# A change to a kernel

A Trainium2 kernel in raw Bass. Each change is traced through the code before it is run; then its result is given, and at the end why.

## The inputs

From the reference program:

~~~python
kernel_name = 'mk_seq_postln_d1_jaxref_r8_2b4ec6'
~~~

The reference program's inputs, by name, type and shape:

~~~text
L0_attn_hidden_states: float32 [8, 1024, 128]
L0_attn_q_w: float32 [1024, 128]
L0_attn_k_w: float32 [256, 128]
L0_attn_v_w: float32 [256, 128]
L0_attn_o_w: float32 [128, 1024]
L0_attn_dw_r: float32 [128, 1, 7]
L0_attn_pw_r: float32 [128, 128]
L0_attn_dw_i: float32 [128, 1, 7]
L0_attn_pw_i: float32 [128, 128]
L0_attn_gate_w: float32 [128, 128]
L0_attn_alpha_raw: float32 [1]
L0_ffn_centroid: float32 [8, 128]
L0_ffn_Wg: float32 [8, 128, 342]
L0_ffn_bg: float32 [8, 342]
L0_ffn_W1: float32 [8, 128, 342]
L0_ffn_b1: float32 [8, 342]
L0_ffn_W2: float32 [8, 342, 128]
L0_ffn_b2: float32 [8, 128]
~~~

## The kernel

This version passes the check below. Parts that the changes do not touch are left out, as marked.

~~~python
from contextlib import ExitStack
import numpy as np
import concourse.bass as bass
from concourse import mybir
P = 128
B, SEQ, D = 8, 1024, 128
C = 64
NC = SEQ // C
FR, FI = C // 2 + 1, C // 2
LOW = 4
HR, HI = FR - LOW, FI - LOW
KS = 7
NH, NKV, HD = 16, 4, 64
NHP = NH // 2
TB = SEQ // P
NT = B * TB
LT = NC * LOW
E, HF, TOPK = 8, 342, 2
HG = HF // 3
NPAIR = E * (E - 1) // 2
EPS = 1e-5
ROW = 144
# ... lines 23 to 35 stand in the diff
U32 = mybir.dt.uint32
I32 = mybir.dt.int32
ALU = mybir.AluOpType
ACT = mybir.ActivationFunctionType
AX = mybir.AxisListType.X
BIG = 3.0e38
MAGIC = 0x5F3759DF
# ... lines 43 to 48 left out
def constants():
    n = np.arange(C)
    parts = {}
# ... lines 52 to 84 left out
    parts = {"ident": np.eye(P)}
# ... lines 86 to 94 left out
    parts["unit"] = np.tile(np.arange(UPAD), (P, 1))
# ... lines 96 to 101 left out
    cols, at = {}, 0
# ... lines 103 to 105 left out
    return np.concatenate(list(parts.values()), axis=1).astype(np.float32), cols
def program(nc, x, qw, kw, vw, ow, dwr, pwr, dwi, pwi, gw, alpha, cent, Wg, bg, W1, b1, W2, b2, cst1, cst2, out):
    c1, c2 = packed(constants())[1], packed(resident_constants())[1]
    n1, n2 = cst1.shape[1], cst2.shape[1]
    rows_dram = nc.dram_tensor("rows_dram", (NT * P, RD), F32).ap()
    rows_t = rows_dram.rearrange("(b j p) d -> b p j d", p=P, j=TB)
    x_t = x.rearrange("b (j p) d -> b p j d", p=P)
    ctx = ExitStack()
    with ctx:
        def sb(name, shape, dt=F32):
            return ctx.enter_context(nc.sbuf_tensor(name, shape, dt))
        ps = ctx.enter_context(nc.psum_tensor("ps", [P, 8, 512], F32))
        cr = sb("cr", [P, n2])
        ident = cr[:, c2["ident"][0]:c2["ident"][1]]
        wts = sb("wts", [P, E, WE], F32R)
        lg = sb("lg", [P, NT, E])
        sq = sb("sq", [P, NT])
        cn = sb("cn", [P, E])
# ... lines 124 to 131 stand in the diff
    ps, cr, ident, wts = (g[k] for k in ("ps", "cr", "ident", "wts"))
    lg, sq, cn, rows_t, x_t, c1 = (g[k] for k in ("lg", "sq", "cn", "rows_t", "x_t", "c1"))
    ctx = ExitStack()
    with ctx:
        def sb(name, shape, dt=F32):
            return ctx.enter_context(nc.sbuf_tensor(name, shape, dt))
# ... lines 138 to 152 left out
        ones = sb("ones", [P, P])
# ... lines 154 to 161 left out
        XR, XI = XF[:, :, 0:FR], XF[:, :, FR:C]
        XL = sb("XL", [P, 2, 2, LT])
        YR = sb("YR", [P, NC, HR])
        YI = sb("YI", [P, NC, HI])
        G = sb("G", [P, 2, TB, C])
        QB = sb("QB", [P, 2, NHP, 2, LT])
        kT = sb("kT", [P, NKV, 2, LT])
        VB = sb("VB", [P, 2, NKV, 2, HD])
# ... lines 170 to 178 left out
        OT = sb("OT", [P, NKV, 2, 2, LT])
        AL = sb("AL", [P, D])
        VT = sb("VT", [P, TB, 2, C])
        Vs = sb("Vs", [P, TB, D])
        x1T = sb("x1T", [P, TB, P])
        bn = sb("bn", [P, TB, 6])
        mv = sb("mv", [P, TB, 2])
        vh = sb("vh", [P, TB])
        y0 = sb("y0", [P, TB])
        ya = sb("ya", [P, TB])
        yb = sb("yb", [P, TB])
        c15 = sb("c15", [P, TB])
        c0 = sb("c0", [P, TB])
# ... lines 192 to 197 stand in the diff
        raw3 = x1T[:, :, :].rearrange("p a b -> p (a b)")
        s = {k: sem("p1_" + k) for k in (
            "const_in", "late_in", "top_two", "raw_in", "raw3_in", "x_in", "xres_in", "w_in", "rows_out", "prep_mm", "prep_cp", "prep_cst", "prep_al", "dw_in",
# ... lines 201 to 207 stand in the diff
        preps = []
        qr = raw.rearrange("p (j d) -> p j d", j=8)
        owr = raw2.rearrange("p (k h a e) -> p k h a e", k=NKV, a=2, h=2)
        kvr = raw3.rearrange("p (j d) -> p j d", j=8)
        for j in range(8):
            preps.append((qr[:, j, :], P))
        for j in range(8):
            preps.append((raw2[:, j * P:(j + 1) * P], P))
        for j in range(8):
            preps.append((kvr[0:E if j == 7 else P, j, :], E if j == 7 else P))
        def steps(eng, step):
            step(0, True, False, False)
            step(1, True, True, False)
            step(2, True, True, True)
            with eng.Fori(3, B) as s_:
                step(s_, True, True, True)
            step(B, False, True, True)
            step(B + 1, False, False, True)
        block = ctx.enter_context(nc.Block())
        @block.sync
        def _(sp):
# ... lines 229 to 240 left out
            def step(t, X, Y, T):
                if X:
                    sp.wait_ge(s["dft_done"], 2 * t)
                    sp.dma_start(xt[:, :, :], x_t[bass.ds(t, 1), :, :, :].rearrange("b p j d -> p (b j) d")).then_inc(s["x_in"], 16)
                    if Y:
                        sp.wait_ge(s["whi_done"], 2 * t)
                        sp.wait_ge(s["wlo_done"], 2 * t)
                    else:
                        sp.wait_ge(s["st_zero"], 1)
                    e = bass.ds(t, 1)
                    sp.dma_start(st[:, 0:HF], g["Wg"][e, :, :].rearrange("a d h -> d (a h)")).then_inc(s["w_in"], 16)
# ... lines 252 to 257 stand in the diff
                if Y:
                    if T:
                        sp.wait_ge(s["x1_done"], TB * (t - 1))
                    sp.dma_start(xres[:, :, :], x_t[bass.ds(t - 1, 1), :, :, :].rearrange("b p j d -> p (b j) d")).then_inc(s["xres_in"], 16)
            steps(sp, step)
            sp.wait_ge(s["rows_out"], 16 * B)
        @block.tensor
        def _(pe):
# ... lines 266 to 276 left out
                def turned(h):
                    pe.wait_ge(s["x1t_ev"], 2 * (t - 2) + h)
                    for j in range(4):
                        mm = pe.transpose(ps[:, 7, j * P:(j + 1) * P], x1s[:, 4 * h + j, :], ident)
                    mm.then_inc(s["t_done"], 1)
# ... lines 282 to 389 left out
        def _(act):
# ... lines 391 to 415 left out
            def step(t, X, Y, T):
                def turned(h):
                    act.wait_ge(s["t_done"], 2 * (t - 2) + h + 1)
                    act.wait_ge(s["r_done"], t - 2)
                    nc.scalar.activation(x1T[:, 4 * h:4 * h + 4, :].rearrange("p j m -> p (j m)"), ps[:, 7, :], ACT.Copy).then_inc(s["x1t_ev"], 1)
# ... lines 421 to 479 left out
                if X:
                    for i, (y, n) in enumerate(((YR, HR), (YI, HI))):
# ... lines 482 to 484 left out
                        nc.scalar.activation(G[:, i, :, 0:2 * n], y[:, :, :].rearrange("p (j c) f -> p j (c f)", c=2), ACT.Gelu).then_inc(s["gelu_done"], 1)
                if T:
                    act.wait_ge(s["x1_done"], TB * (t - 1))
# ... lines 488 to 494 stand in the diff
                                         ACT.Copy).then_inc(s["whi_done"], 1)
                    act.wait_ge(s["xln_done"], t + 1)
                    nc.scalar.activation(gtan[:, :], ps[:, 6, P:P + NC], ACT.Tanh, scale=0.5 / C).then_inc(s["tan_done"], 1)
# ... lines 498 to 500 left out
                    nc.scalar.activation(gate[:, :], gtan[:, :], ACT.Copy, bias=0.5, scale=0.5).then_inc(s["gate_done"], 1)
# ... lines 502 to 509 left out
        def _(dve):
# ... lines 511 to 542 left out
            def step(t, X, Y, T):
# ... lines 544 to 602 left out
                    dve.sem_inc(s["bn_seen"], 1)
# ... lines 604 to 612 left out
                if T and not Y:
                    dve.wait_ge(s["lg_ev"], B - 1)
                    dve.wait_ge(s["sq_done"], TB * (B - 1))
                    links = [0]
# ... lines 617 to 621 left out
                if T:
                    dve.wait_ge(s["r_done"], t - 1)
                    v.tensor_copy(lg[:, bass.ds((t - 2) * TB, TB), :].rearrange("p j e -> p (j e)"), ps[:, 7, 0:TB * E]).then_inc(s["lg_ev"], 1)
            steps(dve, step)
        @block.gpsimd
        def _(pool):
            v = nc.gpsimd
            v.memset(c0[:, :], 0.0)
            v.memset(c15[:, :], 1.5).then_inc(s["c15_done"], 1)
# ... lines 631 to 636 stand in the diff
                            pool.wait_ge(s["pt_done"], 2 * t)
                        v.tensor_tensor(Pb[:, i, :, :], Sb[:, i, :, :], rs[:, i, :].unsqueeze(2).broadcast_to((P, NHP, LT)), ALU.mult).then_inc(s["pn_done"], 1)
                if Y:
                    pool.wait_ge(s["seed_done"], 4 * t)
                    for n in range(3):
                        v.tensor_tensor(ya[:, :], y0[:, :], y0[:, :], ALU.mult).then_inc(s["newton"], 1)
                        pool.wait_ge(s["newton"], 13 * (t - 1) + 4 * n + 1)
                        v.tensor_tensor(yb[:, :], ya[:, :], vh[:, :], ALU.mult).then_inc(s["newton"], 1)
                        pool.wait_ge(s["newton"], 13 * (t - 1) + 4 * n + 2)
                        v.tensor_tensor(yb[:, :], c15[:, :], yb[:, :], ALU.subtract).then_inc(s["newton"], 1)
                        pool.wait_ge(s["newton"], 13 * (t - 1) + 4 * n + 3)
                        ins = v.tensor_tensor(y0[:, :], y0[:, :], yb[:, :], ALU.mult).then_inc(s["newton"], 1)
                        pool.wait_ge(s["newton"], 13 * (t - 1) + 4 * n + 4)
                    v.tensor_tensor(ya[:, :], mv[:, :, 0], y0[:, :], ALU.mult).then_inc(s["newton"], 1)
                    pool.wait_ge(s["newton"], 13 * t)
                    v.tensor_tensor(nmr[:, :], c0[:, :], ya[:, :], ALU.subtract).then_inc(s["rstd_done"], 1)
                if X:
                    pool.wait_ge(s["whi_done"], 2 * (t + 1))
                    e = bass.ds(t, 1)
                    v.tensor_tensor(wts[:, e, 2 * HF:4 * HF].rearrange("p a h -> p (a h)"), st[:, 0:2 * HF],
                                    wts[:, e, 0:2 * HF].rearrange("p a h -> p (a h)").bitcast(F32), ALU.subtract).then_inc(s["wlo_done"], 1)
                    w2 = wts[0:HG + 1, e, W2:WE].rearrange("p a (k w d) -> p (a k) w d", k=3, w=2)
# ... lines 659 to 668 stand in the diff
    rev = g["cr"][:, g["c2"]["rev"][0]:g["c2"]["rev"][1]]
    def part(a):
        return a[:, lo:hi, :]
    def over_e(a):
        return a[:, lo:hi].unsqueeze(2).broadcast_to((P, hi - lo, E))
    def over_t(a):
        return a.unsqueeze(1).broadcast_to((P, hi - lo, E))
# ... lines 676 to 678 left out
    for m, oh in ((m1, oh1), (m2, oh2)):
        link(v.tensor_reduce(m[:, lo:hi], part(dist), AX, ALU.max))
        link(v.tensor_tensor(part(eq), part(dist), over_e(m), ALU.is_equal))
        link(v.tensor_tensor(part(eq), part(eq), over_t(rev), ALU.mult))
        link(v.tensor_reduce(km[:, lo:hi], part(eq), AX, ALU.max))
        link(v.tensor_tensor(part(oh), part(eq), over_e(km), ALU.is_equal))
# ... lines 685 to 691 stand in the diff
    assert NP * NT == 4 * QUARTER and QUARTER <= 512
    with ExitStack() as ctx:
        def sb(name, shape, dt=F32):
            return ctx.enter_context(nc.sbuf_tensor(name, shape, dt))
        def sem(name):
            return ctx.enter_context(nc.semaphore("rt_" + name))
        def con(name, rows=P):
# ... lines 699 to 701 left out
        s1, s2, df, ew, dn, w1, w2 = (sb("r_" + n, [P, NT]) for n in ("s1", "s2", "df", "ew", "dn", "w1", "w2"))
        maskT = sb("maskT", [P, E, NT], BF16)
        OH = sb("OH", [P, NP * NT], BF16)
# ... lines 705 to 708 left out
        zb = sb("zb", [P, P], BF16)
# ... lines 710 to 732 left out
        ut = sb("ut", [1, UPAD])
        parts = nc.dram_tensor("bias_parts", (2, E, 2 * HF), F32R).ap()
# ... lines 735 to 737 left out
        s_bin, s_bsplit, s_bout = (sem(n) for n in ("bias_in", "bias_split", "bias_out"))
        s_one, s_hi, s_hip, s_hit = (sem(n) for n in ("set", "high", "high_place", "high_tile"))
# ... lines 740 to 744 left out
        def _(dve):
# ... lines 746 to 814 left out
                v.tensor_scalar(uhot[:, e, :], con("unit", NT), upos[:, e:e + 1], None, ALU.is_equal)
            v.tensor_copy(ulhs[:, :, 0], con("part", NT).broadcast_to((NT, E)))
            v.tensor_copy(ulhs[:, :, 1], con("ev", NT))
            v.tensor_scalar(ulhs[:, :, 2], con("ev", NT), -float(E), None, ALU.add).then_inc(s_u, 1)
            for c in range(4):
                part = slice(c * NT // 4, (c + 1) * NT // 4)
                shape = (P, NT // 4, P)
                v.tensor_tensor(hieq[:, part, :], iob[:, 0:NT].unsqueeze(1).broadcast_to((P, NT // 4, NT)),
                                hif[:, part].unsqueeze(2).broadcast_to((P, NT // 4, NT)), ALU.is_equal).then_inc(s_hi, 1)
                v.tensor_tensor(lohot[:, part, :], iob[:, :].unsqueeze(1).broadcast_to(shape),
# ... lines 825 to 842 stand in the diff
        @block.scalar
        def _(act):
            act.wait_ge(s_w, 1)
# ... lines 846 to 849 left out
            for c in range(4):
                part = slice(c * NT // 4, (c + 1) * NT // 4)
                act.wait_ge(s_hi, c + 1)
                nc.scalar.activation(hihot[:, part, 0, :], hieq[:, part, :], ACT.Copy, scale=con("part")).then_inc(s_hip, 1)
        @block.gpsimd
        def _(pool):
# ... lines 856 to 865 stand in the diff
            v.tensor_tensor(blo[:, :], braw[:, :], bhi[:, :].bitcast(F32), ALU.subtract).then_inc(s_bsplit, 1)
            for k, part in enumerate((bhi, blo)):
# ... lines 868 to 880 stand in the diff
            pe.wait_ge(s_oh, 1)
            for w, b in ((trimb, 0), (onesb, 4)):
                for c in range(4):
                    mm = pe.matmul(ps[:, b + c, 0:QUARTER], w[:, :], OH[:, c * QUARTER:(c + 1) * QUARTER], start=True, stop=True)
                mm.then_inc(s_mm, 1)
            pe.wait_ge(s_pr, 1)
            pe.transpose(ps[0:NP, 4, 0:NT], pr[:, :], ident[0:NT, 0:NT]).then_inc(s_prc, 1)
# ... lines 888 to 892 left out
            for f, b in enumerate((4, 5, 7)):
                for e in range(E):
                    mm = pe.matmul(ps[0:1, b, 0:UPAD], ulhs[:, e, f:f + 1], uhot[:, e, :], start=(e == 0), stop=(e == E - 1))
# ... lines 896 to 903 left out
            pe.matmul(ps[:, 0, 0:2 * NT], zb[:, :], zb[:, :], start=False, stop=True).then_inc(s_inv, 1)
        @block.sync
        def _(sp):
            sp.dma_start(braw[:, 0:HF], g["bg"]).then_inc(s_bin, 16)
            sp.dma_start(braw[:, HF:], g["b1"]).then_inc(s_bin, 16)
            sp.wait_ge(s_we, 1)
# ... lines 910 to 1186 stand in the diff
_OUTS = [((B, SEQ, D), "float32")]
def kernel(**inputs):
    import concourse.bacc as _bacc
# ... lines 1190 to 1192 left out
    for name in _INS:
        a = np.ascontiguousarray(inputs[name])
        arrays[f"in_{name}_dram"] = a
        args.append(nc.dram_tensor(f"in_{name}_dram", a.shape, mybir.dt.from_np(a.dtype), kind="ExternalInput").ap())
    for name, a in (("tables", packed(constants())[0]), ("resident_tables", packed(resident_constants())[0])):
        arrays[name] = a
        args.append(nc.dram_tensor(name, a.shape, F32, kind="ExternalInput").ap())
    for i, (shape, dtype) in enumerate(_OUTS):
        args.append(nc.dram_tensor(f"out_{i}_dram", shape, mybir.dt.from_np(np.dtype(dtype)), kind="ExternalOutput").ap())
# ... lines 1202 to 1204 left out
~~~

## The check

Each version is built for the chip and then run in the instruction-level simulator with its race detector on. The run must end, and the outputs must be finite and agree with the reference within bounds. A version can fail by a data race, a semaphore race, a deadlock, NaN or inf, wrong values, a read of memory that it has not written, or a refusal by the build. The simulator fills memory that was never written with NaN and refuses most reads of bytes that still belong to an earlier tile. The race detector takes semaphore waits and drains, with what follows from them, as order. Queue order serves between TensorE's matmuls and transposes, except in the row-tile case below; on another engine it does not order a compute instruction's write after an earlier compute instruction's read, whatever the distance. It also counts as data races, when nothing orders them, two engines on one PSUM bank and 32-partition quadrant, reads included; two matmuls from different row tiles of one tiling mode into one bank and quadrant; and two Pool instructions in which different Q7 cores both read or both write the same 16 partitions, the cores being counted from each operand's start partition. A wait on an engine's compute instruction covers its earlier compute instructions. Most reads of SBUF or PSUM bytes last written under another tensor's name are refused, padding included.

## Change 1, to the kernel above

~~~diff
--- before.py
+++ after.py
@@ -23,13 +23,10 @@
 RD = D + E
 UNITS = TOPK * NT + NPAIR - 1
 ITER = (UNITS + 1) // 2
-LAGF = ITER - NT
+SETTLE = ITER - NT
 UPAD = 2 * ITER
 WE = 4 * HF + 6 * D
 W2 = 4 * HF
-FL = LAGF + 10
-STEPS = NT + FL + 2
-BODY = 8
 F32 = mybir.dt.float32
 F32R = mybir.dt.float32r
 BF16 = mybir.dt.bfloat16
@@ -124,8 +121,7 @@
         dist, eq, oh1, oh2 = (sb(k, [P, NT, E]) for k in ("dist", "eq", "oh1", "oh2"))
         m1, m2, km = (sb("r_" + k, [P, NT]) for k in ("m1", "m2", "km"))
         idx = sb("idx", [P, NT], U32)
-        steptab = sb("steptab", [1, STEPS, 8], I32)
-        petab = sb("petab", [1, STEPS + 1, 8], I32)
+        steptab = sb("steptab", [1, ITER, 8], I32)
         phase1(nc, locals())
         phase2(nc, locals())
 def phase1(nc, g):
@@ -192,6 +188,7 @@
         nmr = sb("nmr", [P, TB])
         xsq = sb("xsq", [P, TB, D])
         st = sb("st", [P, 2 * HF + 3 * D])
+        stl = sb("stl", [P, 2 * HF])
         st2 = st[0:HG + 1, 2 * HF:2 * HF + 3 * D].rearrange("p (k d) -> p k d", k=3)
         raw = VT[:, :, :, :].rearrange("p a i b -> p (a i b)")
         raw2 = Vs[:, :, :].rearrange("p a b -> p (a b)")
@@ -201,7 +198,7 @@
             "dft_done", "proj_done", "s_done", "pt_done", "ot_done", "a_done", "vt_done", "pw_done",
             "z_done", "t_done", "r_done", "xln_done",
             "xr_ev", "q_ev", "k_ev", "v_ev", "gelu_done", "pt_ev", "ot_ev", "exp_done", "vs_ev", "gate_done", "tan_done",
-            "x1t_ev", "whi_done", "xln_ev", "st_zero",
+            "x1t_ev", "whi_done", "wsub_done", "xln_ev", "st_zero",
             "xl_done", "conv", "conv_done", "max_done", "sub_done", "sum_done", "rec_done", "al_done", "vg_done", "zs_done",
             "bn_done", "bn_seen", "mv_done", "seed_done", "x1_done", "lg_ev", "sq_done", "wlo_done",
             "pn_done", "c15_done", "newton", "rstd_done")}
@@ -252,6 +249,9 @@
                     sp.dma_start(st[:, HF:2 * HF], g["W1"][e, :, :].rearrange("a d h -> d (a h)")).then_inc(s["w_in"], 16)
                     sp.dma_start(st2[0:HG, :, :], g["W2"][e, :, :].rearrange("a (k p) d -> p (a k) d", p=HG)).then_inc(s["w_in"], 16)
                     sp.dma_start(st2[HG:HG + 1, 0, :], g["b2"][e, :]).then_inc(s["w_in"], 16)
+                    for w, a in enumerate((g["Wg"], g["W1"])):
+                        last = a[e, D - 1:D, :].rearrange("a d h -> (a d) h").broadcast_to((P, HF))
+                        sp.dma_start(stl[:, w * HF:(w + 1) * HF], last).then_inc(s["w_in"], 16)
                 if T:
                     sp.wait_ge(s["x1_done"], TB * (t - 1))
                     sp.dma_start(rows_t[bass.ds(t - 2, 1), :, :, 0:D].rearrange("b p j d -> p (b j) d"), x1s[:, :, :]).then_inc(s["rows_out"], 16)
@@ -488,7 +488,7 @@
                     for j in range(TB):
                         nc.scalar.activation(xsq[:, j, :], x1s[:, j, :], ACT.Square, accum_out=sq[:, bass.ds((t - 2) * TB + j, 1)]).then_inc(s["sq_done"], 1)
                 if X:
-                    act.wait_ge(s["w_in"], 64 * (t + 1))
+                    act.wait_ge(s["wsub_done"], t + 1)
                     e = bass.ds(t, 1)
                     nc.scalar.activation(wts[:, e, 0:2 * HF].rearrange("p a h -> p (a h)"), st[:, 0:2 * HF], ACT.Copy).then_inc(s["whi_done"], 1)
                     nc.scalar.activation(wts[0:HG + 1, e, W2:WE].rearrange("p a (k w d) -> p (a k) w d", k=3, w=2)[:, :, 0, :], st2[:, :, :],
@@ -631,6 +631,8 @@
             pool.wait_ge(s["c15_done"], 1)
             def step(t, X, Y, T):
                 if X:
+                    pool.wait_ge(s["w_in"], 96 * (t + 1))
+                    v.tensor_tensor(st[:, 0:2 * HF], st[:, 0:2 * HF], stl[:, :], ALU.subtract).then_inc(s["wsub_done"], 1)
                     for i in range(2):
                         pool.wait_ge(s["rec_done"], 2 * t + i + 1)
                         if Y:
@@ -659,10 +661,8 @@
                     v.tensor_tensor(w2[:, :, 1, :], st2[:, :, :], w2[:, :, 0, :].bitcast(F32), ALU.subtract).then_inc(s["wlo_done"], 1)
             steps(pool, step)
 def phase2(nc, g):
-    with nc.sbuf_tensor("bias", [2, E * 2 * HF], F32R) as bias:
-        g = dict(g, bias=bias)
-        route(nc, g)
-        experts(nc, g)
+    route(nc, g)
+    experts(nc, g)
 def top_two(nc, g, lo, hi, link):
     v = nc.vector
     lg, sq, cn, dist, eq, oh1, oh2, m1, m2, km = (g[k] for k in ("lg", "sq", "cn", "dist", "eq", "oh1", "oh2", "m1", "m2", "km"))
@@ -685,7 +685,7 @@
         if m is m1:
             link(v.scalar_tensor_tensor(out=part(dist), in0=part(oh), scalar=-BIG, in1=part(dist), op0=ALU.mult, op1=ALU.add))
 def route(nc, g):
-    ps, cr, ident, c2, lg, sq, cn, rows_t, idx, steptab, petab = (g[k] for k in ("ps", "cr", "ident", "c2", "lg", "sq", "cn", "rows_t", "idx", "steptab", "petab"))
+    ps, cr, ident, c2, lg, sq, cn, rows_t, idx, steptab, wts = (g[k] for k in ("ps", "cr", "ident", "c2", "lg", "sq", "cn", "rows_t", "idx", "steptab", "wts"))
     order = pair_order()
     NP = len(order)
     QUARTER = NP * NT // 4
@@ -825,18 +825,16 @@
                                 lof[:, part].unsqueeze(2).broadcast_to(shape), ALU.is_equal).then_inc(s_hot, 1)
             dve.wait_ge(s_tab, 1)
             link(v.tensor_copy(ut[:, :], ps[0:1, 4, 0:UPAD]))
-            def fields(t, f):
-                return steptab[:, t:t + ITER, f:f + 2] if f < 8 else petab[:, t:t + ITER, f - 8:f - 6]
+            def fields(f):
+                return steptab[:, :, f:f + 2]
             def unit(a):
                 return a.rearrange("p (i u) -> p i u", u=2)
             uexp, uwt = unit(ps[0:1, 5, 0:UPAD]), unit(ps[0:1, 7, 0:UPAD])
-            v.tensor_scalar(fields(3, 0), unit(ut[:, :]), float(P), None, ALU.mult)
-            v.tensor_scalar(fields(7, 2), unit(ut[:, :]), float(ROW), None, ALU.mult)
-            v.tensor_scalar(fields(4, 8), uexp, float(WE), None, ALU.mult)
-            v.tensor_scalar(fields(7, 10), uexp, float(WE), None, ALU.mult)
-            v.tensor_scalar(fields(4, 12), uexp, float(2 * HF), None, ALU.mult)
+            v.tensor_scalar(fields(0), unit(ut[:, :]), float(P), None, ALU.mult)
+            v.tensor_scalar(fields(2), unit(ut[:, :]), float(ROW), None, ALU.mult)
+            v.tensor_scalar(fields(6), uexp, float(WE), None, ALU.mult)
             link(v.tensor_scalar(ut[:, :], ut[:, :], float(ROW), float(D + E), ALU.mult, ALU.add))
-            v.tensor_tensor(fields(7, 4), uwt, unit(ut[:, :]), ALU.add)
+            v.tensor_tensor(fields(4), uwt, unit(ut[:, :]), ALU.add)
             dve.wait_ge(s_inv, 1)
             link(v.tensor_copy(inv[:, :], ps[:, 0, 0:2 * NT]))
             link(v.scalar_tensor_tensor(out=idx[:, :], in0=inv[:, NT:], scalar=float(P), in1=inv[:, 0:NT], op0=ALU.mult, op1=ALU.add))
@@ -856,10 +854,8 @@
             v = nc.gpsimd
             v.memset(onesf[:, :], 1.0)
             v.memset(onesb[:, :], 1.0)
-            v.memset(zb[:, :], 0.0)
             v.memset(onese[:, :], 1.0)
-            v.memset(petab[:, :, :], 0)
-            v.memset(steptab[:, :, :], 0).then_inc(s_one, 1)
+            v.memset(zb[:, :], 0.0).then_inc(s_one, 1)
             pool.wait_ge(s_bin, 32)
             v.tensor_copy(bhi[:, :], braw[:, :]).then_inc(s_bsplit, 1)
             pool.wait_ge(s_bsplit, 1)
@@ -868,13 +864,14 @@
                 pool.wait_ge(s_bsplit, k + 1)
                 pool.dma_start(parts[k], part[:, :]).then_inc(s_bout, 16)
             pool.wait_ge(s_bout, 32)
-            pool.dma_start(g["bias"][:, :], parts.rearrange("k e h -> k (e h)")).then_inc(s_bout, 16)
+            for k in range(2):
+                pool.dma_start(wts[D - 1:D, :, 2 * k * HF:2 * (k + 1) * HF], parts[k:k + 1]).then_inc(s_bout, 16)
             for c in range(4):
                 part = slice(c * NT // 4, (c + 1) * NT // 4)
                 pool.wait_ge(s_hi, c + 1)
                 v.tensor_tensor(hihot[:, part, 1, :], hieq[:, part, :], con("iota")[:, part].unsqueeze(2).broadcast_to((P, NT // 4, NT)),
                                 ALU.mult).then_inc(s_hit, 1)
-            pool.wait_ge(s_bout, 48)
+            pool.wait_ge(s_bout, 64)
         @block.tensor
         def _(pe):
             pe.wait_ge(s_one, 1)
@@ -910,277 +907,264 @@
             for b in range(B):
                 sp.dma_start(rows_t[b][:, :, D:RD], we[:, b * TB:(b + 1) * TB, :]).then_inc(s_wd, 16)
             sp.wait_ge(s_wd, 16 * B)
+def finish_groups():
+    groups, k = [], 0
+    while k < NT:
+        n = 8 if k < NT - 16 else 4 if k < NT - 4 else 2
+        groups.append((k, n))
+        k += n
+    return groups
 def experts(nc, g):
-    ps, cr, ident, idx, steptab, petab, rows, out, wts = (g[k] for k in ("ps", "cr", "ident", "idx", "steptab", "petab", "rows_dram", "out", "wts"))
+    ps, cr, ident, idx, steptab, rows, out, wts = (g[k] for k in ("ps", "cr", "ident", "idx", "steptab", "rows_dram", "out", "wts"))
     out_rows = out.rearrange("b s d -> (b s) d")
+    GAHEAD, TAHEAD = 4, 2
+    GATS = 4
+    DONE = SETTLE + 3
+    groups = finish_groups()
+    group_of = [b for b, (_, n) in enumerate(groups) for _ in range(n)]
     with ExitStack() as ctx:
         def sb(name, shape, dt=F32):
             return ctx.enter_context(nc.sbuf_tensor(name, shape, dt))
-        bias = g["bias"]
         xT = sb("xT", [P, NT * P])
         xs = sb("xs", [P, NT, ROW])
-        xg = sb("xg", [P, 2, RD])
-        gi = sb("gi", [P, 2], U32)
-        si = sb("si", [P, 2], U32)
         xh = sb("xh", [P, 2, 2, P], F32R)
         xl = sb("xl", [P, 2, 2, P], F32R)
         sg = sb("sg", [P, 2, HF])
         h = sb("h", [P, 2, 2, HF])
         hh = sb("hh", [HG + 1, 2, 2, 3, P], F32R)
         hl = sb("hl", [HG + 1, 2, 2, 3, P], F32R)
-        ones = sb("ones_f", [P, P])
-        two = sb("two", [2, P], F32R)
-        ys = sb("ys", [P, 2, D])
-        bn = sb("bn2", [P, 2, 6])
-        mv = sb("mv2", [P, 2, 2])
-        va, vh, ya, yb, y0 = (sb(k + "2", [P, 2]) for k in ("va", "vh", "ya", "yb", "y0"))
+        bn = sb("bn2", [P, 8, 6])
+        mv = sb("mv2", [P, 2, 8, 2])
+        nrm = sb("nrm", [P, 2, 8])
+        y0 = sb("y02", [P, 2, 8])
+        va, vh, ya, yb = (sb(k + "2", [P, 8]) for k in ("va", "vh", "ya", "yb"))
         s = {k: ctx.enter_context(nc.semaphore("e_" + k)) for k in (
-            "prep", "dma_turn", "gi_done", "gat0", "gat1", "si_done", "sca0", "sca1",
-            "t_done", "xT_done", "xs_done", "xh_done", "xl_done", "a_done", "sg_done", "h_done",
-            "b_done", "hh_done", "hl_done", "c_done", "acc_done", "bn_seen", "norm", "ys_done")}
-        gat, sca = (s["gat0"], s["gat1"]), (s["sca0"], s["sca1"])
+            "prep", "gat0", "gat1", "gat2", "gat3", "scattered",
+            "xT_done", "xh_done", "xl_done", "g_done", "a_done", "sg_done", "h_done",
+            "b_done", "hh_done", "hl_done", "c_done", "acc_done", "norm", "nrm_done", "ys_done")}
+        gat = tuple(s["gat%d" % i] for i in range(GATS))
         wflat = wts[:, :, :].rearrange("p e w -> p (e w)")
         w2flat = wts[0:HG + 1, :, :].rearrange("p e w -> p (e w)")
         xsflat = xs[:, :, :].rearrange("p t w -> p (t w)")
-        assert FL % 2 == 0 and NT % 2 == 0
-        def flags(t):
-            return (t < NT, 2 <= t < NT + 2, 3 <= t < ITER + 3, 4 <= t < ITER + 4, 6 <= t < ITER + 6, 7 <= t < ITER + 7, FL <= t < NT + FL, FL + 2 <= t < NT + FL + 2,
-                    t > 7, t > FL + 3)
-        def steps(eng, step):
-            t = 0
-            while t < STEPS:
-                f, m = flags(t), 1
-                while t + m < STEPS and flags(t + m) == f:
-                    m += 1
-                if m >= 2 * BODY:
-                    with eng.Fori(0, m // BODY) as i:
-                        for k in range(BODY):
-                            step(BODY * i + (t + k), lambda c, k=k: BODY // 2 * i + (t + k - c) // 2, (t + k) % 2, *f[:8], k % 2)
-                for k in range(m - m % BODY if m >= 2 * BODY else 0, m):
-                    step(t + k, lambda c, k=k: (t + k - c) // 2, (t + k) % 2, *f[:8], None)
-                t += m
-        def first(t):
-            return isinstance(t, int) and t == 4
-        def offsets(engine, t, first, tops, table=None):
+        XTOP, WTOP, RTOP = (NT - 1) * P, (E - 1) * WE, (NT - 1) * ROW
+        def offsets(engine, i, first, tops):
             why = "the table's values are offsets of tiles and experts that exist"
             vals = nc.values_load_multi_w_load_instructions(
-                table if table is not None else steptab[0:1, bass.ds(t, 1), first:first + len(tops)].rearrange("p a f -> p (a f)"), engines=(engine,),
+                steptab[0:1, i, first:first + len(tops)], engines=(engine,),
                 min_val=0, max_val=max(tops), skip_runtime_bounds_check_because=why)[1]
             return [nc.s_assert_within(x, 0, top, skip_runtime_bounds_check_because=why) for x, top in zip(vals, tops)]
-        XTOP, BTOP, WTOP, RTOP = (NT - 1) * P, (E - 1) * 2 * HF, (E - 1) * WE, (NT - 1) * ROW
+        LAST = ITER + 1
         block = ctx.enter_context(nc.Block())
         @block.gpsimd
         def _(pool):
             v = nc.gpsimd
-            v.memset(xs[:, :, RD:ROW], 0.0).then_inc(s["prep"], 1)
-            def step(t, half, par, G, T, X, A, Bf, Cf, F, O, place):
-                if X:
-                    off = offsets(mybir.EngineType.Pool, t, 0, [XTOP] * 2)
-                if O:
-                    k, b = t - FL - 2, par
-                    pool.wait_ge(sca[b], 16 * half(FL + 2))
-                    v.tensor_copy(si[:, b:b + 1], idx[:, bass.ds(k, 1)]).then_inc(s["si_done"], 1)
-                    pool.wait_ge(s["si_done"], k + 1)
-                    pool.wait_ge(s["ys_done"], k + 1)
-                    pool.sem_inc(s["dma_turn"], 1)
-                    v.indirect_dma_start(out_rows, bass.IndirectOffsetOnAxis(si[:, b:b + 1], 0), ys[:, b, :], None).then_inc(sca[b], 16)
-                if X:
+            v.memset(xs[:, 0, RD:ROW], 0.0).then_inc(s["prep"], 1)
+            pool.wait_ge(s["prep"], 5)
+            def gather(k):
+                if k >= GATS:
+                    pool.wait_ge(gat[k % GATS], 16 * (k // GATS))
+                v.indirect_dma_start(xs[:, k, 0:RD], None, rows, bass.IndirectOffsetOnAxis(idx[:, k:k + 1], 0)).then_inc(gat[k % GATS], 16)
+            def scatter(k):
+                pool.wait_ge(s["ys_done"], k + 1)
+                v.indirect_dma_start(out_rows, bass.IndirectOffsetOnAxis(idx[:, k:k + 1], 0), xs[:, k, 0:D], None).then_inc(s["scattered"], 16)
+            sent = 0
+            for t in range(-GAHEAD, LAST + 1):
+                i = t + 1
+                if 0 <= i < ITER:
+                    off = offsets(mybir.EngineType.Pool, i, 0, [XTOP] * 2)
                     for u in range(2):
-                        n = 2 * (t - 3) + u
-                        pool.wait_ge(s["xh_done"], n + 1)
-                        v.tensor_tensor(xl[:, par, u, :], xT[:, bass.ds(off[u], P)], xh[:, par, u, :].bitcast(F32), ALU.subtract).then_inc(s["xl_done"], 1)
-                if G:
-                    if T:
-                        pool.wait_ge(s["xs_done"], t - 1)
-                        pool.wait_ge(s["t_done"], t - 1)
-                    v.tensor_copy(gi[:, par:par + 1], idx[:, bass.ds(t, 1)]).then_inc(s["gi_done"], 1)
-                    pool.wait_ge(s["gi_done"], t + 1)
-                    pool.sem_inc(s["dma_turn"], 1)
-                    v.indirect_dma_start(xg[:, par, :], None, rows, bass.IndirectOffsetOnAxis(gi[:, par:par + 1], 0)).then_inc(gat[par], 16)
-            steps(pool, step)
-            pool.wait_ge(sca[0], 16 * NT // 2)
-            pool.wait_ge(sca[1], 16 * NT // 2)
+                        pool.wait_ge(s["xh_done"], 2 * i + u + 1)
+                        v.tensor_tensor(xl[0:D - 1, i % 2, u, :], xT[0:D - 1, bass.ds(off[u], P)],
+                                        xh[0:D - 1, i % 2, u, :].bitcast(F32), ALU.subtract).then_inc(s["xl_done"], 1)
+                if t + GAHEAD < NT:
+                    gather(t + GAHEAD)
+                while sent < NT and normed_by(groups, group_of, sent, DONE) < t:
+                    scatter(sent)
+                    sent += 1
+            for k in range(sent, NT):
+                scatter(k)
+            pool.wait_ge(s["scattered"], 16 * NT)
         @block.tensor
         def _(pe):
-            def down(t, u, par, T, w2):
-                n = 2 * (t - 7) + u
-                pe.wait_ge(s["hl_done"], n + 1)
-                if u == 1:
-                    pe.wait_ge(s["xT_done"], (t - 1) if T else NT)
-                for k in range(3):
-                    rows, at = HG + 1 if k == 0 else HG, w2 + (W2 + 2 * k * D)
-                    pe.matmul(ps[:, 6 + u, 0:2 * D], hh[0:rows, 1 - par, u, k, :], w2flat[0:rows, bass.ds(at, 2 * D)], start=(k == 0), stop=False)
-                    mm = pe.matmul(ps[:, 6 + u, 0:D], hl[0:rows, 1 - par, u, k, :], w2flat[0:rows, bass.ds(at, D)], start=False, stop=(k == 2))
-                mm.then_inc(s["c_done"], 1)
-            def turn(t, u, par, Cf):
-                n = 2 * (t - 6) + u
-                pe.wait_ge(s["h_done"], n + 1)
-                if Cf:
-                    pe.wait_ge(s["hl_done"], n - 1)
-                for k in range(3):
-                    mm = pe.transpose(ps[0:HG, 4 + u, k * P:(k + 1) * P], h[:, par, u, k * HG:(k + 1) * HG], ident)
-                mm.then_inc(s["b_done"], 1)
-            def up(t, u, par, w1, b1):
-                n = 2 * (t - 4) + u
-                if not first(t):
-                    pe.wait_ge(s["sg_done"], n - 1)
-                    pe.wait_ge(s["h_done"], n - 1)
+            def up(t, w1):
                 for w in range(2):
-                    pe.matmul(ps[:, 2 * u + w, 0:HF], two[:, :], bias[:, bass.ds(b1 + w * HF, HF)], start=True, stop=False)
-                pe.wait_ge(s["xl_done"], n + 1)
-                for k, (a, b) in enumerate(((xh, 0), (xl, 0), (xh, 2 * HF))):
-                    for w in range(2):
-                        mm = pe.matmul(ps[:, 2 * u + w, 0:HF], a[:, 1 - par, u, :], wflat[:, bass.ds(w1 + (b + w * HF), HF)],
-                                       start=False, stop=(k == 2))
-                mm.then_inc(s["a_done"], 1)
-            both = []
-            def step(t, half, par, G, T, X, A, Bf, Cf, F, O, place):
-                if A or Cf:
-                    tops = [WTOP] * 4 + [BTOP] * 2
-                    if place == 0:
-                        both[:] = offsets(mybir.EngineType.PE, t, 0, tops + [WTOP] * 2 + tops,
-                                          petab[0:1, bass.ds(t, 2), :].rearrange("p a f -> p (a f)")[:, 0:14])
-                        off = both[0:6]
-                    elif place == 1:
-                        off = both[8:14]
-                    else:
-                        off = offsets(mybir.EngineType.PE, t, 0, tops, petab[0:1, bass.ds(t, 1), 0:6].rearrange("p a f -> p (a f)"))
+                    if w == 0:
+                        pe.wait_ge(s["xl_done"], 2 * (t + 1))
+                        if t:
+                            pe.wait_ge(s["sg_done"], t)
+                    elif t:
+                        pe.wait_ge(s["h_done"], t)
+                    for u in range(2):
+                        for k, (a, b) in enumerate(((xh, 0), (xl, 0), (xh, 2 * HF))):
+                            mm = pe.matmul(ps[:, 2 * w + u, 0:HF], a[:, t % 2, u, :], wflat[:, bass.ds(w1[u] + (b + w * HF), HF)],
+                                           start=(k == 0), stop=(k == 2))
+                    mm.then_inc(s["g_done"] if w == 0 else s["a_done"], 1)
+            def turn(t):
                 for u in range(2):
-                    if Bf:
-                        turn(t, u, par, Cf)
-                    if A:
-                        up(t, u, par, off[u], off[4 + u])
-                if T:
-                    pe.wait_ge(gat[par], 16 * half(0))
-                    pe.wait_ge(s["xT_done"], t - 2)
-                    if Cf:
-                        pe.wait_ge(s["acc_done"], 4 * (t - 7))
-                    pe.transpose(ps[:, 7, 2 * P:3 * P], xg[:, par, 0:D], ident).then_inc(s["t_done"], 1)
-                if Cf:
-                    pe.wait_ge(s["acc_done"], 4 * (t - 7))
-                    for u in range(2):
-                        down(t, u, par, T, off[2 + u])
-            pe.wait_ge(s["prep"], 4)
-            steps(pe, step)
+                    for k in range(3):
+                        mm = pe.transpose(ps[0:HG, 4 + u, k * P:(k + 1) * P], h[:, t % 2, u, k * HG:(k + 1) * HG], ident)
+                return mm
+            def down(t, w1):
+                if t:
+                    pe.wait_ge(s["acc_done"], 4 * t)
+                for u in range(2):
+                    for k in range(3):
+                        n, at = HG + 1 if k == 0 else HG, w1[u] + (W2 + 2 * k * D)
+                        pe.matmul(ps[:, 6 + u, 0:2 * D], hh[0:n, t % 2, u, k, :], w2flat[0:n, bass.ds(at, 2 * D)], start=(k == 0), stop=False)
+                        mm = pe.matmul(ps[:, 6 + u, 0:D], hl[0:n, t % 2, u, k, :], w2flat[0:n, bass.ds(at, D)], start=False, stop=(k == 2))
+                    mm.then_inc(s["c_done"], 1)
+            pe.wait_ge(s["prep"], 5)
+            w1 = {}
+            for t in range(-TAHEAD, LAST + 1):
+                if 0 <= t < ITER:
+                    if t == 0:
+                        w1[0] = offsets(mybir.EngineType.PE, 0, 6, [WTOP] * 2)
+                    up(t, w1[t])
+                if t + 1 < ITER and t >= 0:
+                    w1[t + 1] = offsets(mybir.EngineType.PE, t + 1, 6, [WTOP] * 2)
+                k, b = t + TAHEAD, t - 1
+                if 1 <= b:
+                    pe.wait_ge(s["hl_done"], b)
+                if 1 <= k <= NT:
+                    pe.wait_ge(s["xT_done"], k)
+                if k < NT:
+                    pe.wait_ge(gat[k % GATS], 16 * (k // GATS + 1))
+                    mm = pe.transpose(ps[:, 5, 3 * P:4 * P], xs[:, k, 0:D], ident)
+                if 0 <= b < ITER:
+                    pe.wait_ge(s["h_done"], b + 1)
+                    mm = turn(b)
+                if k < NT or 0 <= b < ITER:
+                    mm.then_inc(s["b_done"], 1)
+                if t >= 2:
+                    if t == LAST:
+                        pe.wait_ge(s["hl_done"], ITER)
+                    down(t - 2, w1[t - 2])
         @block.scalar
         def _(act):
-            def step(t, half, par, G, T, X, A, Bf, Cf, F, O, place):
-                if X:
-                    off = offsets(mybir.EngineType.Activation, t, 0, [XTOP] * 2)
-                def turned(u):
-                    act.wait_ge(s["b_done"], 2 * (t - 6) + u + 1)
-                    if Cf:
-                        act.wait_ge(s["c_done"], 2 * (t - 7))
-                    nc.scalar.activation(hh[0:HG, par, u, :, :].rearrange("p k m -> p (k m)"), ps[0:HG, 4 + u, 0:3 * P], ACT.Copy).then_inc(s["hh_done"], 1)
-                if Bf:
-                    turned(0)
-                if X:
+            def normed(k):
+                b = group_of[k]
+                j = k - groups[b][0]
+                act.wait_ge(s["nrm_done"], b + 1)
+                nc.scalar.activation(xs[:, k, 0:D], xs[:, k, 0:D], ACT.Identity, bias=nrm[:, b % 2, j:j + 1],
+                                     scale=y0[:, b % 2, j:j + 1]).then_inc(s["ys_done"], 1)
+            sent = 0
+            for t in range(-TAHEAD, LAST + 1):
+                i, k, b = t + 1, t + TAHEAD, t - 1
+                if 0 <= i < ITER:
+                    off = offsets(mybir.EngineType.Activation, i, 0, [XTOP] * 2)
+                    act.wait_ge(s["xT_done"], min(i + 1, NT))
+                    if i >= 2:
+                        act.wait_ge(s["a_done"], i - 1)
                     for u in range(2):
-                        act.wait_ge(s["xT_done"], (t - 2) if T else NT)
-                        if A:
-                            act.wait_ge(s["a_done"], 2 * (t - 4))
-                        nc.scalar.activation(xh[:, par, u, :], xT[:, bass.ds(off[u], P)], ACT.Copy).then_inc(s["xh_done"], 1)
-                def silu(u):
-                    n = 2 * (t - 4) + u
-                    act.wait_ge(s["a_done"], n + 1)
-                    if not first(t):
-                        act.wait_ge(s["h_done"], n - 1)
-                    nc.scalar.activation(sg[:, u, :], ps[:, 2 * u, 0:HF], ACT.Silu).then_inc(s["sg_done"], 1)
-                if A:
-                    silu(0)
-                if Bf:
-                    turned(1)
-                if A:
-                    silu(1)
-                if T:
-                    act.wait_ge(s["t_done"], t - 1)
-                    nc.scalar.activation(xT[:, bass.ds((t - 2) * P, P)], ps[:, 7, 2 * P:3 * P], ACT.Copy).then_inc(s["xT_done"], 1)
-                    nc.scalar.activation(xs[:, bass.ds(t - 2, 1), 0:RD].rearrange("p a m -> p (a m)"), xg[:, par, :], ACT.Copy).then_inc(s["xs_done"], 1)
-            steps(act, step)
+                        nc.scalar.activation(xh[0:D - 1, i % 2, u, :], xT[0:D - 1, bass.ds(off[u], P)], ACT.Copy).then_inc(s["xh_done"], 1)
+                n = 0
+                while sent < NT and n < 2 and normed_by(groups, group_of, sent, DONE) <= t:
+                    normed(sent)
+                    sent += 1
+                    n += 1
+                if 0 <= t < ITER:
+                    act.wait_ge(s["g_done"], t + 1)
+                    if t:
+                        act.wait_ge(s["h_done"], t)
+                    nc.scalar.activation(sg[:, :, :], ps[:, 0:2, 0:HF], ACT.Silu).then_inc(s["sg_done"], 1)
+                if k < NT:
+                    act.wait_ge(s["b_done"], k + 1)
+                    nc.scalar.activation(xT[:, k * P:(k + 1) * P], ps[:, 5, 3 * P:4 * P], ACT.Copy).then_inc(s["xT_done"], 1)
+                if 0 <= b < ITER:
+                    act.wait_ge(s["b_done"], b + TAHEAD + 2)
+                    nc.scalar.activation(hh[0:HG, b % 2, :, :, :].rearrange("p u k m -> p u (k m)"), ps[0:HG, 4:6, 0:3 * P],
+                                         ACT.Copy).then_inc(s["hh_done"], 1)
+            for k in range(sent, NT):
+                normed(k)
         @block.vector
         def _(dve):
             v = nc.vector
-            v.memset(ones[:, :], 1.0).then_inc(s["norm"], 1)
-            dve.wait_ge(s["norm"], 1)
-            v.tensor_copy(two[:, :], ones[0:2, :]).then_inc(s["prep"], 1)
-            last = ones[96:HG + 1, :].unsqueeze(1).broadcast_to((HG + 1 - 96, 2, P))
-            for b in range(2):
-                v.tensor_copy(hh[96:HG + 1, b, :, 0, :], last).then_inc(s["norm"], 1)
-            dve.wait_ge(s["norm"], 3)
-            for b in range(2):
-                v.tensor_tensor(hl[96:HG + 1, b, :, 0, :], last, hh[96:HG + 1, b, :, 0, :].bitcast(F32), ALU.subtract).then_inc(s["prep"], 1)
-            def piece(k, pair, at, acc):
-                rows2 = xs[:, bass.ds(k, 2), 0:D]
-                def after(n):
-                    dve.wait_ge(s["norm"], 17 * pair + n + 3)
+            v.memset(xh[96:P, :, :, :].bitcast(F32), 1.0).then_inc(s["prep"], 1)
+            v.memset(xl[96:P, :, :, :].bitcast(F32), 0.0).then_inc(s["prep"], 1)
+            v.memset(hh[96:HG + 1, :, :, 0, :].bitcast(F32), 1.0).then_inc(s["prep"], 1)
+            v.memset(hl[96:HG + 1, :, :, 0, :].bitcast(F32), 0.0).then_inc(s["prep"], 1)
+            dve.wait_ge(s["prep"], 5)
+            links = [0]
+            def after(ins):
+                links[0] += 1
+                ins.then_inc(s["norm"], 1)
+            def settled():
+                dve.wait_ge(s["norm"], links[0])
+            def piece(b, at):
+                k0, n = groups[b]
+                p = b % 2
+                if at < n:
+                    dve.wait_ge(s["acc_done"], 4 * min(k0 + at + SETTLE + 1, ITER))
+                    after(v.bn_stats(bn[:, at, :], xs[:, k0 + at, 0:D]))
+                    return False
+                at -= n
                 if at == 0:
-                    dve.wait_ge(s["acc_done"], acc)
-                    for j in range(2):
-                        v.bn_stats(bn[:, j, :], rows2[:, j, :]).then_inc(s["norm"], 1)
+                    settled()
+                    if b >= 2:
+                        dve.wait_ge(s["ys_done"], groups[b - 1][0])
+                    for j in range(n):
+                        after(v.bn_aggr(mv[:, p, j, :], bn[:, j, :]))
                 if at == 1:
-                    after(2)
-                    dve.sem_inc(s["bn_seen"], 1)
-                    for j in range(2):
-                        v.bn_aggr(mv[:, j, :], bn[:, j, :]).then_inc(s["norm"], 1)
+                    settled()
+                    after(v.tensor_scalar(va[:, 0:n], mv[:, p, 0:n, 1], EPS, None, ALU.add))
                 if at == 2:
-                    after(4)
-                    v.tensor_scalar(va[:, :], mv[:, :, 1], EPS, None, ALU.add).then_inc(s["norm"], 1)
+                    settled()
+                    after(v.tensor_scalar(ya[:, 0:n].bitcast(I32), va[:, 0:n].bitcast(I32), 1, None, ALU.arith_shift_right))
+                    after(v.tensor_scalar(vh[:, 0:n], va[:, 0:n], -0.5, None, ALU.mult))
                 if at == 3:
-                    after(5)
-                    v.tensor_scalar(ya[:, :].bitcast(I32), va[:, :].bitcast(I32), 1, None, ALU.arith_shift_right).then_inc(s["norm"], 1)
-                    v.tensor_scalar(vh[:, :], va[:, :], -0.5, None, ALU.mult).then_inc(s["norm"], 1)
-                if at == 4:
-                    after(7)
-                    v.tensor_scalar(y0[:, :].bitcast(I32), ya[:, :].bitcast(I32), -1, MAGIC, ALU.mult, ALU.add).then_inc(s["norm"], 1)
-                if 5 <= at < 14:
-                    after(at + 3)
+                    settled()
+                    after(v.tensor_scalar(y0[:, p, 0:n].bitcast(I32), ya[:, 0:n].bitcast(I32), -1, MAGIC, ALU.mult, ALU.add))
+                if 4 <= at < 13:
+                    settled()
+                    if at % 3 == 1:
+                        after(v.tensor_tensor(ya[:, 0:n], y0[:, p, 0:n], y0[:, p, 0:n], ALU.mult))
                     if at % 3 == 2:
-                        v.tensor_tensor(ya[:, :], y0[:, :], y0[:, :], ALU.mult).then_inc(s["norm"], 1)
+                        after(v.tensor_tensor(yb[:, 0:n], ya[:, 0:n], vh[:, 0:n], ALU.mult))
                     if at % 3 == 0:
-                        v.tensor_tensor(yb[:, :], ya[:, :], vh[:, :], ALU.mult).then_inc(s["norm"], 1)
-                    if at % 3 == 1:
-                        v.scalar_tensor_tensor(out=y0[:, :], in0=yb[:, :], scalar=1.5, in1=y0[:, :], op0=ALU.add, op1=ALU.mult).then_inc(s["norm"], 1)
-                if at == 14:
-                    after(17)
-                    for j in range(2):
-                        dve.wait_ge(sca[j], 16 * pair)
-                        v.tensor_scalar(ys[:, j, :], rows2[:, j, :], mv[:, j, 0:1], y0[:, j:j + 1], ALU.subtract, ALU.mult).then_inc(s["ys_done"], 1)
-            def step(t, half, par, G, T, X, A, Bf, Cf, F, O, place):
-                at = [8 * par]
-                def norm():
-                    if F:
-                        piece(t - par - FL, half(FL + par), at[0], 4 * (t - 7) if Cf else 4 * ITER)
-                    at[0] += 1
-                if Cf:
-                    off = offsets(mybir.EngineType.DVE, t, 0, [XTOP] * 2 + [RTOP] * 2 + [RTOP + D + E] * 2)
-                for u in range(2):
-                    if Bf:
-                        n = 2 * (t - 6) + u
-                        dve.wait_ge(s["hh_done"], n + 1)
-                        v.tensor_tensor(hl[0:HG, par, u, :, :].rearrange("p k m -> p (k m)"), ps[0:HG, 4 + u, 0:3 * P],
-                                        hh[0:HG, par, u, :, :].rearrange("p k m -> p (k m)").bitcast(F32), ALU.subtract).then_inc(s["hl_done"], 1)
-                    norm()
-                    if A:
-                        n = 2 * (t - 4) + u
-                        if Bf:
-                            dve.wait_ge(s["b_done"], 2 * (t - 6) + u + 1)
-                        dve.wait_ge(s["sg_done"], n + 1)
-                        v.tensor_tensor(h[:, par, u, :], ps[:, 2 * u + 1, 0:HF], sg[:, u, :], ALU.mult).then_inc(s["h_done"], 1)
-                    norm()
-                norm()
-                norm()
-                for u in range(2):
-                    if Cf:
-                        n = 2 * (t - 7) + u
-                        dve.wait_ge(s["xs_done"], (t - 6) if T else NT)
-                        dve.wait_ge(s["c_done"], n + 1)
-                        row = xsflat[:, bass.ds(off[2 + u], D)]
+                        after(v.scalar_tensor_tensor(out=y0[:, p, 0:n], in0=yb[:, 0:n], scalar=1.5, in1=y0[:, p, 0:n], op0=ALU.add, op1=ALU.mult))
+                if at == 13:
+                    settled()
+                    v.scalar_tensor_tensor(out=nrm[:, p, 0:n], in0=mv[:, p, 0:n, 0], scalar=-1.0, in1=y0[:, p, 0:n],
+                                           op0=ALU.mult, op1=ALU.mult).then_inc(s["nrm_done"], 1)
+                return at == 13
+            at = [0, 0]
+            def norm(t):
+                b, j = at
+                if b == len(groups):
+                    return
+                k0, n = groups[b]
+                if j < n and t < k0 + j + DONE:
+                    return
+                at[:] = [b + 1, 0] if piece(b, j) else [b, j + 1]
+            for t in range(LAST + 1):
+                if 0 <= t < ITER:
+                    dve.wait_ge(s["sg_done"], t + 1)
+                    dve.wait_ge(s["a_done"], t + 1)
+                    v.tensor_tensor(h[:, t % 2, :, :], ps[:, 2:4, 0:HF], sg[:, :, :], ALU.mult).then_inc(s["h_done"], 1)
+                norm(t)
+                b = t - 1
+                if 0 <= b < ITER:
+                    dve.wait_ge(s["hh_done"], b + 1)
+                    v.tensor_tensor(hl[0:HG, b % 2, :, :, :].rearrange("p u k m -> p u (k m)"), ps[0:HG, 4:6, 0:3 * P],
+                                    hh[0:HG, b % 2, :, :, :].rearrange("p u k m -> p u (k m)").bitcast(F32), ALU.subtract).then_inc(s["hl_done"], 1)
+                norm(t)
+                c = t - 2
+                if c >= 0:
+                    off = offsets(mybir.EngineType.DVE, c, 2, [RTOP] * 2 + [RTOP + D + E] * 2)
+                    for u in range(2):
+                        dve.wait_ge(s["c_done"], 2 * c + u + 1)
+                        row = xsflat[:, bass.ds(off[u], D)]
                         for k in range(2):
-                            dve.wait_ge(s["acc_done"], 2 * n + k)
-                            v.scalar_tensor_tensor(out=row, in0=ps[:, 6 + u, k * D:(k + 1) * D], scalar=xsflat[:, bass.ds(off[4 + u], 1)], in1=row,
+                            if 4 * c + 2 * u + k:
+                                dve.wait_ge(s["acc_done"], 4 * c + 2 * u + k)
+                            v.scalar_tensor_tensor(out=row, in0=ps[:, 6 + u, k * D:(k + 1) * D], scalar=xsflat[:, bass.ds(off[2 + u], 1)], in1=row,
                                                    op0=ALU.mult, op1=ALU.add).then_inc(s["acc_done"], 1)
-                    norm()
-            steps(dve, step)
+                            norm(t)
+            while at[0] < len(groups):
+                norm(LAST + DONE)
+def normed_by(groups, group_of, k, done):
+    k0, n = groups[group_of[k]]
+    return max(k0 + n - 1 + done + 5, k - 1 + done + 5)
 _INS = ["L0_attn_hidden_states", "L0_attn_q_w", "L0_attn_k_w", "L0_attn_v_w", "L0_attn_o_w", "L0_attn_dw_r", "L0_attn_pw_r",
         "L0_attn_dw_i", "L0_attn_pw_i", "L0_attn_gate_w", "L0_attn_alpha_raw", "L0_ffn_centroid", "L0_ffn_Wg", "L0_ffn_bg",
         "L0_ffn_W1", "L0_ffn_b1", "L0_ffn_W2", "L0_ffn_b2"]
~~~

### Trace

**Step 1. The hunks in order.**
- Constants: `SETTLE` replaces `LAGF`; `FL`, `STEPS`, `BODY` go.
- `steptab` becomes `[1, ITER, 8]`; `petab` goes.
- Phase 1: new `stl` [P, 684], new semaphore `wsub_done`, two more weight DMAs (`w_in` 96 a step), a Pool subtract into `st`, and ACT waits `wsub_done`.
- Phase 2: the `bias` tensor goes; `route` takes `wts`, writes the table through `fields(f)`, drops two memsets, and DMAs the bias into partition 127 of `wts`.
- `experts`: unrolled. Gathers land directly in `xs`, scatters read `xs`, ACT normalizes `xs` in place. Banks 0-3 are up, 4-5 turn plus the x transpose, 6-7 down. Semaphores are renamed.

**Step 2. Numbers.** NT = 64, UNITS = 128 + 28 - 1 = 155, ITER = 78, UPAD = 156, SETTLE = 14, DONE = 17, LAST = 79. Tables shrink from 2880 + 2912 bytes to 2496, while phase 1 gains 2736 for `stl`. Phase 2 loses 21888 for `bias`. Space closes.

**Step 3. Phase 1.** Six DMAs of 16 give `96 * (t + 1)`. The next step's DMAs wait `whi_done` 2t, behind `wsub_done`, and `wlo_done` 2t, so `st` and `stl` are free. Can Pool's early wait deadlock? At step t, sp needs `dft_done` 2t, `whi_done` 2t and `wlo_done` 2t, all from steps up to t-1. Pool's `wlo` reads `st` after `whi_done`, which follows `wsub_done`. This closes.

**Step 4. Is the algebra right?** A layernormed row sums to zero, so subtracting weight row 127 preserves the product, and channel 127 is free for the bias. `xh` row 127 is 1 and `xl` row 127 is 0, giving bhi + blo. `pool.wait_ge(s_bout, 64)` is 32 + 32. All eight columns of `steptab` are written: fields 0, 2, 4, 6, two each, for 78 rows.

**Step 5. Preparation.** `prep` reaches 5: one from Pool, four from DVE. ACT writes `xh` only after `xT_done`, behind `b_done` from PE, which waited 5. The memsets write F32R tiles through `.bitcast(F32)`; whether a builder check objects to that the Trainium skill does not say. 1.0 and 0.0 need no rounding, so values are sound.

**Step 6. Banks.** `b_done` after PE trip t is t + 3; ACT waits k + 1 = t + 3 and b + 4 = t + 3. Trip 1: k = 3, `xT_done` 3, then turn(0). Trip 2: `hl_done` 1 before writing bank 5, `xT_done` 4. Trip 62: k = 64 still waits `xT_done` 64. DVE's `hl` read follows `hh_done`, which is behind ACT's bank-5 read. Banks 0-1 wait `sg_done` t, 2-3 wait `h_done` t, 6-7 wait `acc_done` 4t. No PSUM conflict appears.

**Step 7. Double buffers.** `xh` waits `a_done` i-1, so up(i-2) has ended. `hh` at b waits `b_done` of trip b + 1, after down(b-2). `h` waits `a_done` t + 1, after turn(t-2). These hold.

**Step 8. Can scatters deadlock Pool?** Group 0: `normed_by` is 0 + 7 + 17 + 5 = 29. DVE finishes its pieces at trip 26 (j = 7 first at 24, then 5, 6 and 3 pieces). ACT normalizes two tiles a trip, 29 to 32. Pool at trip 30 waits `ys_done` 8, having already made xl(31) and gather(34). ACT trip 32 needs `a_done` 32, that is up(31), which needs nothing of Pool later than xl(31). It proceeds. For group 48, DVE ends at trip 70, `normed_by` is 73. The tail uses norm(96), past 63 + 17. No cycle.

**Step 9. DVE statistics.** Tile k ends by unit 2k + 28, iteration k + 14, matching `4 * min(k0 + at + SETTLE + 1, ITER)`. Reuse of `bn`, `va`, `ya` follows `settled()`. `mv`, `y0` and `nrm` alternate and wait `ys_done` of `groups[b - 1][0]`. Fine.

**Step 10. Padded units.** There are 156 slots and at most 155 units, so the last slot (iteration 77, u = 1) is always empty. With no one-hot match, `ut` is 0 and `uwt` is 0: the row offset `fields(2)` is 0 and the weight offset is D + E = 136, zeroed by `v.memset(xs[:, 0, RD:ROW], 0.0)`. The value added is zero. The position code is partly left out, but 155 exceeds every real index.

**Step 11. Does that empty unit touch a live tile?** Its instruction still runs `out=row ... in1=row` on `xs[:, 0, 0:D]`. By trip 79 tile 0 has been normalized and handed to `scatter(0)`, which reads `xs[:, k, 0:D]` by DMA. ACT's write is ordered: normed(0) precedes silu(29), and DVE waits `sg_done`. The DMA's read is another matter. It increments `scattered`, whose only wait is `pool.wait_ge(s["scattered"], 16 * NT)` at Pool's end. DVE never waits it, directly or through another engine.

**Step 12. Might something else order it?** Later gathers use the same Pool queue, and their `gat` waits reach DVE through PE and `c_done`. The Trainium skill's DMA page says nothing orders DMAs across the 16 engines, and the completion semaphore is the ordering an author has; it does allow that within one engine's queue a later completion implies earlier reads ended. Whether that counts is uncertain, because the check takes semaphore waits and drains as order. The removed code scattered from separate `ys` and waited `sca` before reuse, so a late add into tile 0 was harmless there.

**Step 13. Other DMA reads.** `gather(k)` waits its own `gat` four tiles back, and each tile is gathered once. PE's read of `xs[:, k, 0:D]` precedes DVE's accumulation through `c_done`. No further fault.

**Step 14. Weighing.** Values, counts and banks hold. The one exposed pair is the empty unit's write to tile 0 against the unawaited scatter read of the same bytes. It occurs on every input because slot 155 is always empty. A data race is the forecast; the residual chance of passing rests on the detector crediting later gathers on the queue, and a smaller chance of build refusal on the F32 memsets.

Verdict before the run: it fails with a data race (chance of passing: 36 in 100).

### Result

The version passed the check.

## Why change 1 passed

A near version failed with a data race:

~~~text
RaceCondition: Serialization hazard (Pool instruction with Q7 core 6 writing SBUF partitions 96-111 then Pool instruction with Q7 core 0 writing SBUF partitions 96-111): the earlier instruction is Pool instruction #174 and engine Pool is only synchronized with Pool instructions through #173 when the current instruction issues; two Q7 cores both reading, or both writing, the same 16 SBUF partitions at the same time can corrupt data and hang the Pool engine (seen on trn2 hardware). Make the Pool engine wait for the earlier instruction's completion before it issues the current one.
Earlier instruction:
[cut]
~~~

From that version to this one:

~~~diff
--- before.py
+++ after.py
@@ -960,6 +960,5 @@
             v = nc.gpsimd
             v.memset(xs[:, 0, RD:ROW], 0.0).then_inc(s["prep"], 1)
-            v.memset(xl[96:P, :, :, :].bitcast(F32), 0.0).then_inc(s["prep"], 1)
-            pool.wait_ge(s["prep"], 2)
+            pool.wait_ge(s["prep"], 5)
             def gather(k):
                 if k >= GATS:
@@ -1082,4 +1081,5 @@
             v = nc.vector
             v.memset(xh[96:P, :, :, :].bitcast(F32), 1.0).then_inc(s["prep"], 1)
+            v.memset(xl[96:P, :, :, :].bitcast(F32), 0.0).then_inc(s["prep"], 1)
             v.memset(hh[96:HG + 1, :, :, 0, :].bitcast(F32), 1.0).then_inc(s["prep"], 1)
             v.memset(hl[96:HG + 1, :, :, 0, :].bitcast(F32), 0.0).then_inc(s["prep"], 1)
~~~

The easiest place to break was the set-up of the constant rows of `xl`. The near version had Pool run `v.memset(xs[:, 0, RD:ROW], 0.0)`, whose operand starts at partition 0, and directly afterwards `v.memset(xl[96:P, :, :, :].bitcast(F32), 0.0)`, whose operand starts at partition 96. With cores counted from the operand's start, core 6 writes partitions 96-111 in the first and core 0 writes them in the second. No wait stood between them, because `pool.wait_ge(s["prep"], 2)` came after both. The message reports exactly those cores and partitions. Instruction #174 is likely the `xs` memset, since its text is cut. The deciding rule comes from the check and the message.

The passing version puts the `xl` memset on the Vector engine. Pool then meets `pool.wait_ge(s["prep"], 5)`, which needs all five increments, Pool's own included. Pool's printed later writes of `xl[0:D - 1, ...]` start at partition 0, so they keep one core map, and they follow the memset.

The suspected scatter race was not reported. Later gathers on Pool's DMA queue, awaited by the TensorEngine through `gat`, likely supply the order: the Trainium skill's DMA page says that a later descriptor's completion on one engine's queue means earlier ones have finished reading.

On a chip. No chip run of this version is shown, and a pass in the simulator leaves that open.

The trace in hindsight. Step 14's forecast went wrong. Step 12 had stated the rule that "within one engine's queue a later completion implies earlier reads ended" and called its weight uncertain; step 14 then forecast a race as though that did not count. The chain is printed: `gather(35)` is issued after `scatter(0)`, `pe.wait_ge(gat[k % GATS], ...)` awaits it, and `c_done` carries that to the Vector engine long before iteration 77. Step 11 was right that `scattered` itself is awaited only at Pool's end, but if this chain counts, as the pass suggests, the scatter's read is ordered without it. That the detector credits it is likely, not shown by a message.

Step 5 listed "one from Pool, four from DVE" but never asked why `xl[96:P, ...]` is set by the Vector engine, or which Q7 cores a Pool operand starting at 96 would use. That was the real risk, and the engine choice closes it. No step compared the start partitions of Pool's operands. The counts in steps 2 and 8 hold on recount.

To carry over. When a change adds Pool instructions on partial partition ranges, compare operand start partitions with neighbouring Pool instructions and find the wait between any that differ. Before calling a DMA's read unordered, follow the awaited completions of later DMAs on the same queue.
